# A change to a kernel

A Trainium2 kernel in raw Bass. Each change is traced through the code before it is run; then its result is given, and at the end why.

## The kernel

This version passes the check below. Parts that the changes do not touch are left out, as marked.

~~~python
from contextlib import ExitStack
import numpy as np
import concourse.bass as bass
from concourse import mybir
def gnn_layer(nc, x, src, dst, edge_attr, wm000, wm011, wm101, wm110, lm0, lm1,
              wu000, wu011, wu101, wu110, lu0, lu1, out):
    f32, i32 = mybir.dt.float32, mybir.dt.int32
    ALU, ACT, AX = mybir.AluOpType, mybir.ActivationFunctionType, mybir.AxisListType
    N, D = x.shape
    E = src.shape[0]
    M0, M1 = lm0.shape[0], lm1.shape[0]
    V = 3 * M1
    P = 128
    NB = 25
    B = N // NB
    assert B * NB == N and B <= P and M0 + V == D
    EC = -(-E // P)
    TAIL = E - (P - 1) * EC
    assert 0 < TAIL <= EC
    SC = 17
    NSC = EC // SC
    assert NSC * SC == EC
    REC = 6
    GT = 4
    GE = GT * P
    NG = (E - NB) // GE + NB
    NSLOT = 4
    NT = NG * GT
    DUMP = P * NT
    NPAD = P * EC - E
    GH, GD, GR, GV = 0, D, 2 * D, 2 * D + 3 * M0
    GW = GV + M1
    HALF = GW // 2
    NCH = -(-GW // P)
    GREST = GW - (NCH - 1) * P
    MAGIC = 12582912.0
    FAN_M = M0 + M1
# ... lines 38 to 40 left out
    C0 = M0 * M0 // P
    C1 = M1 * M1 // P
    NC = C0 + C1
    TQ = 4
    NQ = NC // TQ
    VP = 16
    h_dram = nc.dram_tensor("h_dram", (N, D), f32, kind="Internal").ap()
    rec_dram = nc.dram_tensor("rec_dram", (P * NT + NPAD, REC), f32, kind="Internal").ap()
    ctx = ExitStack()
    with ctx:
        def sb(name, shape, dt=f32):
            return ctx.enter_context(nc.sbuf_tensor(name, shape, dt))
        def sem(name):
            return ctx.enter_context(nc.semaphore(name))
        h_sb = sb("h_sb", [B, NB, D])
        hx_sb = sb("hx_sb", [B, NB, D])
        G = sb("G", [P, NB, 2, HALF])
        ident = sb("ident", [P, P])
        Wm = sb("Wm", [P, NCH, D])
        W0 = sb("W0", [P, NC, M0])
        W011 = sb("W011", [M0, M1, M1])
        W101 = sb("W101", [M0, M1, M1])
        L0 = sb("L0", [M0, M0])
        L1 = sb("L1", [V, V])
# ... lines 65 to 71 left out
        HB = (NB + 1) // 2
        ZB = -(-NT * REC // GW)
        early = ExitStack()
        def eb(name, shape, dt=f32):
            return early.enter_context(nc.sbuf_tensor(name, shape, dt))
# ... lines 77 to 90 left out
        stage = eb("stage", [P, 2, SC, REC])
        stage_row = eb("stage_row", [P, 2, SC], i32)
        mv = eb("mv", [B, 4, NB])
        big = early.enter_context(nc.sbuf_tensor("one_hot_blocks", [P, NB + 1, EC], f32))
        scan = early.enter_context(nc.sbuf_tensor("running_places", [P, HB, EC], f32))
        cps = early.enter_context(nc.psum_tensor("count_prefix", [P, 2, NB + 1], f32))
        with early, nc.Block() as block:
            @block.sync
            def _(sp):
                sp.wait_ge(s["edge_memset"], 3)
                for tile, dram in ((src_i, src), (dst_i, dst)):
                    sp.dma_start(tile[0:P - 1, :], dram[0:(P - 1) * EC].rearrange("(p t) -> p t", t=EC)
                                 ).then_inc(s["edges_loaded"], 16)
                    sp.dma_start(tile[P - 1:P, 0:TAIL], dram[(P - 1) * EC:E].rearrange("(p t) -> p t", p=1)
                                 ).then_inc(s["edges_loaded"], 16)
                sp.dma_start(ea[0:P - 1, :, :], edge_attr[0:(P - 1) * EC, :].rearrange("(p t) c -> p t c", t=EC)
                             ).then_inc(s["attrs_loaded"], 16)
                sp.dma_start(ea[P - 1:P, 0:TAIL, :], edge_attr[(P - 1) * EC:E, :].rearrange("(p t) c -> p t c", p=1)
                             ).then_inc(s["attrs_loaded"], 16)
                sp.dma_start(hx_sb[:, :, :], x.rearrange("(b p) f -> p b f", p=B)).then_inc(s["nodes_loaded"], 16)
                sp.wait_ge(s["consts_made"], 1)
                sp.dma_start(rec_dram[0:P * NT, :].rearrange("(p t) c -> p (t c)", p=P),
                             G[:, 0:ZB, :, :].rearrange("p b i f -> p (b i f)")[:, 0:NT * REC]
                             ).then_inc(s["zero_sent"], 16)
                sp.wait_ge(s["weights_zeroed"], 2)
                wl = s["weights_loaded"]
                def rows(r0, n, c0, w):
                    done = 0
                    while done < n:
                        c, p = divmod(r0 + done, P)
                        m = min(n - done, P - p)
                        sp.dma_start(Wm[p:p + m, c, c0:c0 + w.shape[1]], w[done:done + m, :]).then_inc(wl, 16)
                        done += m
                        loads.append(1)
                pass
                rows(GH, M0, 0, lm0)
                rows(GD, M0, 0, wm000[:, 0, :])
                rows(GV, M1, 0, wm110[:, 0, :])
                for k in range(3):
                    rows(GH + M0 + k * M1, M1, M0 + k * M1, lm1)
                    rows(GD + M0 + k * M1, M1, M0 + k * M1, wm101[:, 0, :])
                    rows(GR + k * M0, M0, M0 + k * M1, wm011[:, 0, :])
                    sp.dma_start(L1[k * M1:(k + 1) * M1, k * M1:(k + 1) * M1], lu1).then_inc(wl, 16)
                sp.dma_start(L0[:, :], lu0).then_inc(wl, 16)
                sp.dma_start(W0[:, 0:C0, :], wu000.rearrange("u v w -> (u v) w").rearrange("(c p) w -> p c w", p=P)
                             ).then_inc(wl, 16)
                sp.dma_start(W0[:, C0:NC, :], wu110.rearrange("u v w -> (u v) w").rearrange("(c p) w -> p c w", p=P)
                             ).then_inc(wl, 16)
                sp.dma_start(W011[:, :, :], wu011).then_inc(wl, 16)
                sp.dma_start(W101[:, :, :], wu101.rearrange("u v w -> v u w")).then_inc(wl, 16)
                n_weights.append(len(loads) + 3 + 5)
                sp.wait_ge(s["h_ready"], 2)
                sp.dma_start(h_dram.rearrange("(b p) f -> p b f", p=B), h_sb[:, :, :]).then_inc(s["h_stored"], 16)
                sp.wait_ge(s["h_stored"], 16)
            @block.gpsimd
            def _(pool):
                pool.memset(src_i[96:P, TAIL:EC], N).then_inc(s["edge_memset"], 1)
                pool.memset(dst_i[96:P, TAIL:EC], 0).then_inc(s["edge_memset"], 1)
                pool.memset(ea[96:P, TAIL:EC, :], 0.0).then_inc(s["edge_memset"], 1)
                pool.wait_ge(s["edge_memset"], 3)
                pool.memset(G[:, 0:ZB, :, :], 0.0).then_inc(s["consts_made"], 1)
                pool.memset(ones[:, :], 1.0).then_inc(s["consts_made"], 1)
                pool.memset(lower[:, :], 0.0).then_inc(s["consts_made"], 1)
                pool.memset(ident[:, :], 0.0).then_inc(s["consts_made"], 1)
                pool.wait_ge(s["consts_made"], 4)
                pool.affine_select(out=lower[:, :], in_=lower[:, :], compare_op=ALU.is_ge, fill=1.0,
                                   base=0, pattern=[[-1, P]], channel_multiplier=1).then_inc(s["consts_made"], 1)
                pool.affine_select(out=ident[:, :], in_=ident[:, :], compare_op=ALU.not_equal, fill=1.0,
                                   base=0, pattern=[[-1, P]], channel_multiplier=1).then_inc(s["consts_made"], 1)
                pool.iota(gidx[:, :], pattern=[[1, NG]], base=0, channel_multiplier=0,
                          allow_small_or_imprecise_dtypes=True).then_inc(s["consts_made"], 1)
                pool.wait_ge(s["consts_made"], 7)
                pool.memset(Wm[:, :, :], 0.0).then_inc(s["weights_zeroed"], 1)
                pool.memset(L1[:, :], 0.0).then_inc(s["weights_zeroed"], 1)
                pool.memset(G[:, ZB:NB, :, :], 0.0).then_inc(s["G_zeroed"], 1)
                pool.wait_ge(s["zero_sent"], 16)
                def step(t, slot):
                    pool.wait_ge(s[f"staged{slot}"], 4 * (t // 2 + 1))
                    for j in range(SC):
                        pool.indirect_dma_start(rec_dram, bass.IndirectOffsetOnAxis(ap=stage_row[:, slot, j:j + 1], axis=0),
                                                stage[:, slot, j, :], None).then_inc(s[f"scattered{slot}"], 16)
                with pool.Fori(0, NSC // 2) as i:
                    for slot in range(2):
                        pool.wait_ge(s[f"staged{slot}"], 4 * i + 4)
                        pool.sem_inc(s["scatters_begun"], 1)
                        for j in range(SC):
                            pool.indirect_dma_start(
                                rec_dram, bass.IndirectOffsetOnAxis(ap=stage_row[:, slot, j:j + 1], axis=0),
                                stage[:, slot, j, :], None).then_inc(s[f"scattered{slot}"], 16)
                for t in range(NSC // 2 * 2, NSC):
                    step(t, t % 2)
                pool.wait_ge(s["scattered0"], 16 * SC * ((NSC + 1) // 2))
                pool.wait_ge(s["scattered1"], 16 * SC * (NSC // 2))
            @block.tensor
            def _(pe):
                pe.wait_ge(s["consts_made"], 7)
                pe.wait_ge(s["counts_ready"], 1)
                pe.matmul(cps[:, 0, :], lower[:, :], cnt[:, :], start=True, stop=True)
                pe.matmul(cps[:, 1, :], ones[:, :], cnt[:, :], start=True, stop=True).then_inc(s["prefix_ready"], 1)
# ... lines 190 to 194 left out
                def step(c0, slot, value):
                    act.wait_ge(s[f"scattered{slot}"], value) if value is not None else None
                    cols = bass.ds(c0, SC)
                    act.activation(stage_row[:, slot, :], row_f[:, cols], ACT.Copy).then_inc(s[f"staged{slot}"], 1)
                    act.activation(stage[:, slot, :, 0], local[:, cols], ACT.Copy).then_inc(s[f"staged{slot}"], 1)
                    act.activation(stage[:, slot, :, 1].bitcast(i32), dst_i[:, cols], ACT.Copy
                                   ).then_inc(s[f"staged{slot}"], 1)
                    act.activation(stage[:, slot, :, 2:6], ea[:, cols, :], ACT.Copy).then_inc(s[f"staged{slot}"], 1)
# ... lines 203 to 208 left out
                def scaled(ap, c):
                    act.activation(ap, ap, ACT.Copy, scale=float(c)).then_inc(ws, 1)
# ... lines 211 to 315 left out
        rec = sums.enter_context(nc.sbuf_tensor("rec", [P, NSLOT, GT, REC], f32))
        Z = sums.enter_context(nc.sbuf_tensor("Z", [P, NSLOT, GT, GW], f32))
        O = sums.enter_context(nc.sbuf_tensor("O", [P, NSLOT, GT, B], f32))
        rv = sums.enter_context(nc.sbuf_tensor("rv", [P, 2, GT, 3, M1], f32))
        rs = sums.enter_context(nc.sbuf_tensor("rs", [P, 2, GT, M1], f32))
        nodes = sums.enter_context(nc.sbuf_tensor("node_numbers", [P, B], f32))
        gp = sums.enter_context(nc.psum_tensor("G_part", [P, 2, 2, 512], f32))
# ... lines 323 to 327 left out
        LOOPS, LEFT = divmod(NG, NSLOT)
        rec_rows = rec_dram[0:P * NT, :].rearrange("(p t) c -> p t c", p=P)
        def groups(eng, body):
            with eng.Fori(0, LOOPS) as i:
                for slot in range(NSLOT):
# ... lines 333 to 335 left out
        with sums, nc.Block() as block:
            @block.sync
            def _(sp):
                def load(g, turn, slot):
                    sp.wait_ge(q["G_part_ready"], g + 1)
                    sp.dma_start(rec[:, slot, :, :], rec_rows[:, bass.ds(g * GT, GT), :]).then_inc(rec_in[slot], 16)
                groups(sp, load)
            @block.gpsimd
            def _(pool):
                pool.iota(nodes[:, :], pattern=[[1, B]], base=1, channel_multiplier=0,
                          allow_small_or_imprecise_dtypes=True).then_inc(q["numbers_made"], 1)
                def gather(g, turn, slot):
                    pool.wait_ge(q["G_part_ready"], g + 1)
                    pool.wait_ge(rec_in[slot], turn * 16 + 16)
                    pool.sem_inc(q["gathers_begun"], 1)
                    for j in range(GT):
                        pool.indirect_dma_start(
                            Z[:, slot, j, 0:D], None, h_dram,
                            bass.IndirectOffsetOnAxis(ap=rec[:, slot, j, 1:2].bitcast(i32), axis=0)
                        ).then_inc(gathered[slot], 16)
                groups(pool, gather)
            @block.scalar
            def _(act):
                def dist(g, turn, slot):
                    act.wait_ge(gathered[slot], turn * (16 * GT) + 16 * GT)
                    for j in range(GT):
                        act.activation(Z[:, slot, j, GD:GD + D], Z[:, slot, j, GH:GH + D], ACT.Copy,
                                       scale=rec[:, slot, j, 5:6]).then_inc(q["dist_products"], 1)
                groups(act, dist)
            @block.tensor
            def _(pe):
                pe.sem_inc(q["G_part_ready"], NSLOT)
                def product(g, turn, slot):
                    pe.wait_ge(q["products"], 3 * g + 3)
                    pe.wait_ge(q["dist_products"], GT * g + GT)
                    pe.wait_ge(q["G_added"], g + 1)
                    for j in range(GT):
                        for i in range(2):
                            last = pe.matmul(gp[0:B, slot % 2, i, 0:HALF], O[:, slot, j, :],
                                             Z[:, slot, j, i * HALF:(i + 1) * HALF], start=j == 0, stop=j == GT - 1)
                    last.then_inc(q["G_part_ready"], 1)
                groups(pe, product)
            @block.vector
            def _(dve):
                dve.sem_inc(q["G_added"], 2)
                dve.wait_ge(q["numbers_made"], 1)
                def add(g, slot, at):
                    dve.wait_ge(q["G_part_ready"], g + 1 + NSLOT)
                    dve.wait_ge(q["G_added"], g + 2)
                    dve.tensor_tensor(G[0:B, bass.ds(at, 1), :, :], G[0:B, bass.ds(at, 1), :, :],
                                      gp[0:B, slot % 2:slot % 2 + 1, :, 0:HALF], ALU.add).then_inc(q["G_added"], 1)
                def products(g, turn, slot):
                    c = rec[:, slot, :, :]
                    zs = Z[:, slot, :, :]
                    h = slot % 2
                    dve.wait_ge(rec_in[slot], turn * 16 + 16)
                    dve.wait_ge(q["G_part_ready"], g + 1)
                    dve.tensor_tensor(O[:, slot, :, :], nodes[:, None, :].broadcast_to([P, GT, B]),
                                      c[:, :, 0:1].broadcast_to([P, GT, B]), ALU.is_equal).then_inc(q["products"], 1)
                    dve.wait_ge(gathered[slot], turn * (16 * GT) + 16 * GT)
                    dve.tensor_tensor(rv[:, h, :, :, :], zs[:, :, M0:D].rearrange("p j (k u) -> p j k u", k=3),
                                      c[:, :, 2:5].unsqueeze(3).broadcast_to([P, GT, 3, M1]), ALU.mult
# ... lines 398 to 424 left out
        def ub(name, shape):
            return up.enter_context(nc.sbuf_tensor(name, shape, f32))
        Gs = ub("Gs", [B, 2, GW])
        hs = ub("hs", [B, 2, D])
        GT_ = ub("GT", [P, 2, NCH, B])
        h0T = ub("h0T", [M0, 2, B])
        h1T = ub("h1T", [V, 2, B])
        a_sb = ub("agg", [B, 2, D])
        a0T = ub("a0T", [M0, 2, B])
        C = ub("C", [B, 2, 3, 2 * M1])
        pairs = ub("pairs", [B, 2, NC * P])
        q3 = ub("q3", [B, 3, M1 * M1])
        PT = ub("PT", [P, 2, TQ, B])
        prod = ub("prod", [B, 3, 2 * M1, M1])
        vsum = ub("vsum", [B, 2, 3, M1])
        o1 = ub("o1", [B, 2, V])
        res = ub("res", [B, 2, D])
        psA = up.enter_context(nc.psum_tensor("psA", [P, 512], f32))
        psO = up.enter_context(nc.psum_tensor("psO", [P, 512], f32))
        psT = up.enter_context(nc.psum_tensor("psT", [P, 4, 512], f32))
        psP = up.enter_context(nc.psum_tensor("psP", [P, 2, 512], f32))
        u = {n: sem(n) for n in (
            "block_staged", "staged_free", "trA", "evacA", "C_ready", "T_ready", "T_free",
            "pairs_v", "pairs_p", "p_step", "chunks_tr", "chunks_out", "pt_free", "O_ready", "O_free",
            "prod_done", "vsum_done", "o1_done", "res_done", "store_free", "a_transposes_begun")}
        stored = [sem("stored0"), sem("stored1")]
        def blocks(eng, body):
            with eng.Fori(0, NB // 2) as i:
                for slot in range(2):
                    body(i * 2 + slot, i, slot)
            for b in range(NB // 2 * 2, NB):
                body(b, NB // 2, b % 2)
        out_v = out.rearrange("(b p) f -> p b f", p=B)
        with up, nc.Block() as block:
            @block.scalar
            def _(act):
                act.sem_inc(u["evacA"], 1)
                act.sem_inc(u["chunks_out"], 2)
                def step(b, turn, slot):
                    act.wait_ge(u["staged_free"], b + 1)
                    act.activation(Gs[:, slot, :], G[0:B, bass.ds(b, 1), :, :].rearrange("p b i f -> p (b i f)"),
                                   ACT.Copy).then_inc(u["block_staged"], 1)
                    act.activation(hs[:, slot, :], h_sb[:, bass.ds(b, 1), :].rearrange("p b f -> p (b f)"),
                                   ACT.Copy).then_inc(u["block_staged"], 1)
                    act.wait_ge(u["trA"], 4 * b + 1)
                    act.activation(GT_[:, slot, 0:4, :], psA[:, 0:4 * B].rearrange("p (c n) -> p c n", c=4), ACT.Copy
                                   ).then_inc(u["evacA"], 1)
                    act.wait_ge(u["trA"], 4 * b + 2)
                    act.activation(GT_[0:GREST, slot, 4, :], psA[0:GREST, 0:B], ACT.Copy).then_inc(u["evacA"], 1)
                    act.activation(h0T[:, slot, :], psA[0:M0, B:2 * B], ACT.Copy).then_inc(u["evacA"], 1)
                    act.activation(h1T[:, slot, :], psA[0:V, 2 * B:3 * B], ACT.Copy).then_inc(u["evacA"], 1)
                    act.wait_ge(u["trA"], 4 * b + 3)
                    act.activation(a_sb[:, slot, :], psA[0:B, 0:D], ACT.Copy).then_inc(u["evacA"], 1)
                    act.activation(C[:, slot, :, 0:M1], psA[0:B, M0:D].rearrange("p (k u) -> p k u", k=3), ACT.Copy
                                   ).then_inc(u["evacA"], 1)
                    act.activation(C[:, slot, :, M1:2 * M1], hs[:, slot, M0:D].rearrange("p (k u) -> p k u", k=3),
                                   ACT.Copy).then_inc(u["evacA"], 1)
                    act.wait_ge(u["trA"], 4 * b + 4)
                    act.activation(a0T[:, slot, :], psA[0:M0, 0:B], ACT.Copy).then_inc(u["evacA"], 1)
                    for c in range(NQ):
                        act.wait_ge(u["chunks_tr"], b * NQ + c + 1)
                        act.wait_ge(u["pt_free"], b * NQ + c + 1)
                        act.activation(PT[:, c % 2, :, :], psP[:, c % 2, 0:TQ * B].rearrange("p (c n) -> p c n", c=TQ),
                                       ACT.Copy).then_inc(u["chunks_out"], 1)
                blocks(act, step)
            NEV = 8
            @block.tensor
            def _(pe):
                pe.sem_inc(u["staged_free"], 2)
                pe.sem_inc(u["pt_free"], 2)
                def step(b, turn, slot):
                    idn = ident[0:B, 0:B]
                    pe.wait_ge(u["block_staged"], 2 * b + 2)
                    pe.wait_ge(u["evacA"], NEV * b + 1)
                    for c in range(4):
                        last = pe.transpose(psA[:, c * B:(c + 1) * B], Gs[:, slot, c * P:(c + 1) * P], idn)
                    last.then_inc(u["trA"], 1)
                    pe.wait_ge(u["evacA"], NEV * b + 2)
                    pe.transpose(psA[0:GREST, 0:B], Gs[:, slot, 4 * P:GW], idn)
                    pe.transpose(psA[0:M0, B:2 * B], hs[:, slot, 0:M0], idn)
                    pe.transpose(psA[0:V, 2 * B:3 * B], hs[:, slot, M0:D], idn).then_inc(u["trA"], 1)
                    pe.wait_ge(u["evacA"], NEV * b + 5)
                    for c in range(NCH):
                        k = P if c < NCH - 1 else GREST
                        last = pe.matmul(psA[0:B, 0:D], GT_[0:k, slot, c, :], Wm[0:k, c, :],
                                         start=c == 0, stop=c == NCH - 1)
                    last.then_inc(u["trA"], 1)
                    pe.wait_ge(u["evacA"], NEV * b + 8)
                    pe.sem_inc(u["a_transposes_begun"], 1)
                    pe.transpose(psA[0:M0, 0:B], a_sb[:, slot, 0:M0], idn).then_inc(u["trA"], 1)
                    pe.wait_ge(u["T_free"], b + 1)
                    for i in range(2):
                        pe.matmul(psT[0:B, i, :], h0T[:, slot, :], W011[:, i * 16:(i + 1) * 16, :].rearrange("p v w -> p (v w)"),
                                  start=True, stop=True)
                    pe.wait_ge(u["evacA"], NEV * b + 9)
                    for i in range(2):
                        last = pe.matmul(psT[0:B, 2 + i, :], a0T[:, slot, :],
                                         W101[:, i * 16:(i + 1) * 16, :].rearrange("p v w -> p (v w)"), start=True, stop=True)
                    last.then_inc(u["T_ready"], 1)
                    pe.wait_ge(u["O_free"], b + 1)
                    pe.matmul(psO[0:B, M0:D], h1T[:, slot, :], L1[:, :], start=True, stop=True)
                    pe.matmul(psO[0:B, 0:M0], h0T[:, slot, :], L0[:, :], start=True, stop=False)
                    for c in range(NQ + 1):
                        if c < NQ:
                            if c == 0:
                                pe.wait_ge(u["pairs_v"], b + 1)
                                pe.wait_ge(u["pairs_p"], 2 * b + 3)
                            pe.wait_ge(u["chunks_out"], b * NQ + c + 1)
# ... lines 533 to 536 left out
                            last.then_inc(u["chunks_tr"], 1)
                        if c > 0:
                            e = c - 1
                            pe.wait_ge(u["chunks_out"], b * NQ + e + 3)
                            for m in range(TQ):
                                ch = e * TQ + m
                                last = pe.matmul(psO[0:B, 0:M0], PT[:, e % 2, m, :], W0[:, ch, :],
                                                 start=False, stop=ch == NC - 1)
                            last.then_inc(u["pt_free"], 1)
                    pe.wait_ge(u["pt_free"], b * NQ + NQ + 2)
                    pe.sem_inc(u["O_ready"], 1)
                    pe.sem_inc(u["staged_free"], 1)
                blocks(pe, step)
            @block.gpsimd
            def _(pool):
                pool.sem_inc(u["pairs_p"], 1)
                def step(b, turn, slot):
                    pool.wait_ge(u["evacA"], NEV * b + 8)
                    pool.wait_ge(u["staged_free"], b + 1)
                    a, h = a_sb[:, slot, :], hs[:, slot, :]
                    pool.wait_ge(u["pairs_p"], 2 * b + 1)
                    for k in range(3):
                        lo = M0 + k * M1
                        pool.tensor_tensor(q3[:, k, :].rearrange("p (u v) -> p u v", v=M1),
                                           h[:, lo:lo + M1].unsqueeze(2).broadcast_to([B, M1, M1]),
                                           a[:, None, lo:lo + M1].broadcast_to([B, M1, M1]), ALU.mult
                                           ).then_inc(u["p_step"], 1)
                    dst = pairs[:, slot, C0 * P:NC * P]
                    pool.wait_ge(u["p_step"], 4 * b + 3)
                    pool.tensor_tensor(q3[:, 0, :], q3[:, 0, :], q3[:, 1, :], ALU.add
                                       ).then_inc(u["p_step"], 1)
                    pool.wait_ge(u["p_step"], 4 * b + 4)
                    pool.tensor_tensor(dst, q3[:, 0, :], q3[:, 2, :], ALU.add).then_inc(u["pairs_p"], 1)
                    pool.tensor_tensor(pairs[:, slot, (M0 - VP) * M0:M0 * M0].rearrange("p (u v) -> p u v", v=M0),
                                       h[:, M0 - VP:M0].unsqueeze(2).broadcast_to([B, VP, M0]),
                                       a[:, None, 0:M0].broadcast_to([B, VP, M0]), ALU.mult
                                       ).then_inc(u["pairs_p"], 1)
                blocks(pool, step)
            @block.vector
            def _(dve):
                dve.sem_inc(u["T_free"], 1)
                dve.sem_inc(u["O_free"], 1)
                def finish(b, slot):
                    at = bass.ds(b, 1)
                    dve.wait_ge(u["O_ready"], b + 1)
                    o = res[:, slot, :]
                    dve.tensor_tensor(o1[:, slot, :], psO[0:B, M0:D], vsum[:, slot, :, :].rearrange("p k w -> p (k w)"),
                                      ALU.add).then_inc(u["o1_done"], 1)
                    dve.tensor_tensor(o[:, None, 0:M0], psO[0:B, None, 0:M0], hx_sb[:, at, 0:M0], ALU.add
                                      ).then_inc(u["res_done"], 1)
                    dve.wait_ge(u["o1_done"], b + 1)
                    dve.tensor_tensor(o[:, None, M0:D].rearrange("p b (u k) -> p b u k", k=3),
                                      o1[:, slot, None, :].rearrange("p b (k u) -> p b u k", k=3),
                                      hx_sb[:, at, M0:D].rearrange("p b (u k) -> p b u k", k=3), ALU.add
                                      ).then_inc(u["res_done"], 1)
                    dve.wait_ge(u["res_done"], 2 * b + 2)
                    dve.sem_inc(u["O_free"], 1)
                def step(b, turn, slot):
                    dve.wait_ge(u["evacA"], NEV * b + 8)
                    dve.wait_ge(u["staged_free"], b + 1)
                    a, h = a_sb[:, slot, :], hs[:, slot, :]
                    dve.tensor_tensor(pairs[:, slot, 0:(M0 - VP) * M0].rearrange("p (u v) -> p u v", v=M0),
                                      h[:, 0:M0 - VP].unsqueeze(2).broadcast_to([B, M0 - VP, M0]),
                                      a[:, None, 0:M0].broadcast_to([B, M0 - VP, M0]), ALU.mult
                                      ).then_inc(u["pairs_v"], 1)
                    dve.wait_ge(u["T_ready"], b + 1)
                    for k in range(3):
                        last = dve.tensor_tensor(
                            prod[:, k, :, :], psT[0:B, :, :].rearrange("p i (c w) -> p (i c) w", w=M1),
                            C[:, slot, k, :].unsqueeze(2).broadcast_to([B, 2 * M1, M1]), ALU.mult)
                        last.then_inc(u["prod_done"], 1)
                    dve.wait_ge(u["prod_done"], 3 * b + 3)
                    dve.sem_inc(u["T_free"], 1)
                    dve.tensor_reduce(vsum[:, slot, :, :], prod[:, :, :, :].rearrange("p k c w -> p k w c"), AX.X, ALU.add
                                      ).then_inc(u["vsum_done"], 1)
                    dve.wait_ge(u["vsum_done"], b + 1)
                    dve.wait_ge(u["store_free"], b + 1)
                    finish(b, slot)
                blocks(dve, step)
            @block.sync
            def _(sp):
                def store(b, turn, slot):
                    sp.wait_ge(u["res_done"], 2 * b + 2)
                    sp.dma_start(out_v[:, bass.ds(b, 1), :], res[:, slot, None, :]).then_inc(stored[slot], 16)
                    sp.wait_ge(stored[slot], turn * 16 + 16)
                    sp.sem_inc(u["store_free"], 1)
                sp.sem_inc(u["store_free"], 2)
                blocks(sp, store)
                sp.wait_ge(stored[0], 16 * ((NB + 1) // 2))
                sp.wait_ge(stored[1], 16 * (NB // 2))
_INS = ["x", "src", "dst", "edge_attr_4"] + ["L0_gnn_" + n for n in (
    "wm000", "wm011", "wm101", "wm110", "lm0", "lm1", "wu000", "wu011", "wu101", "wu110", "lu0", "lu1")]
def kernel(**inputs):
# ... lines 630 to 633 left out
    for name in _INS:
        a = np.ascontiguousarray(inputs[name])
        arrays[f"in_{name}"] = a
        args.append(nc.dram_tensor(f"in_{name}", a.shape, mybir.dt.from_np(a.dtype), kind="ExternalInput").ap())
    shape = arrays["in_x"].shape
    args.append(nc.dram_tensor("out", shape, mybir.dt.float32, kind="ExternalOutput").ap())
# ... lines 640 to 643 left out
~~~

## The check

Each version is built for the chip and then run in the instruction-level simulator with its race detector on. The run must end, and the outputs must be finite and agree with the reference within bounds. A version can fail by a data race, a semaphore race, a deadlock, NaN or inf, wrong values, a read of memory that it has not written, or a refusal by the build. The simulator fills memory that was never written with NaN and refuses most reads of bytes that still belong to an earlier tile.

## Change 1, to the kernel above

~~~diff
--- before.py
+++ after.py
@@ -44,6 +44,7 @@
     TQ = 4
     NQ = NC // TQ
     VP = 16
+    VA = 15
     h_dram = nc.dram_tensor("h_dram", (N, D), f32, kind="Internal").ap()
     rec_dram = nc.dram_tensor("rec_dram", (P * NT + NPAD, REC), f32, kind="Internal").ap()
     ctx = ExitStack()
@@ -444,184 +445,241 @@
         psT = up.enter_context(nc.psum_tensor("psT", [P, 4, 512], f32))
         psP = up.enter_context(nc.psum_tensor("psP", [P, 2, 512], f32))
         u = {n: sem(n) for n in (
-            "block_staged", "staged_free", "trA", "evacA", "C_ready", "T_ready", "T_free",
-            "pairs_v", "pairs_p", "p_step", "chunks_tr", "chunks_out", "pt_free", "O_ready", "O_free",
-            "prod_done", "vsum_done", "o1_done", "res_done", "store_free", "a_transposes_begun")}
+            "block_staged", "preparing", "prepared", "T_ready", "products_made", "vsum_ready",
+            "pairs_by_vector", "pairs_by_pool", "pairs_by_scalar", "pool_step",
+            "chunks_transposed", "chunks_copied", "chunks_summed", "o1_ready", "res_ready", "res_stored",
+            "a0_transposes_begun")}
+        NPREP = 8
+        out_v = out.rearrange("(b p) f -> p b f", p=B)
+        PREP_AT = (0, 1, 2, 4)
+        T_AT = 6
         stored = [sem("stored0"), sem("stored1")]
-        def blocks(eng, body):
-            with eng.Fori(0, NB // 2) as i:
+        def pipelined(eng, step):
+            loops = (NB - 2) // 2
+            with eng.Fori(0, loops) as i:
                 for slot in range(2):
-                    body(i * 2 + slot, i, slot)
-            for b in range(NB // 2 * 2, NB):
-                body(b, NB // 2, b % 2)
-        out_v = out.rearrange("(b p) f -> p b f", p=B)
+                    step(i * 2 + slot, slot, i * 2 + slot + 1)
+            for b in range(2 * loops, NB):
+                step(b, b % 2, b + 1 if b + 1 < NB else None)
+        def pairs_free(b):
+            return 1 if isinstance(b, int) and b == 0 else b * NQ - NQ + 2
         with up, nc.Block() as block:
             @block.scalar
             def _(act):
-                act.sem_inc(u["evacA"], 1)
-                act.sem_inc(u["chunks_out"], 2)
-                def step(b, turn, slot):
-                    act.wait_ge(u["staged_free"], b + 1)
+                act.sem_inc(u["chunks_copied"], 2)
+                act.sem_inc(u["prepared"], 1)
+                def stage(b, slot):
                     act.activation(Gs[:, slot, :], G[0:B, bass.ds(b, 1), :, :].rearrange("p b i f -> p (b i f)"),
                                    ACT.Copy).then_inc(u["block_staged"], 1)
                     act.activation(hs[:, slot, :], h_sb[:, bass.ds(b, 1), :].rearrange("p b f -> p (b f)"),
                                    ACT.Copy).then_inc(u["block_staged"], 1)
-                    act.wait_ge(u["trA"], 4 * b + 1)
-                    act.activation(GT_[:, slot, 0:4, :], psA[:, 0:4 * B].rearrange("p (c n) -> p c n", c=4), ACT.Copy
-                                   ).then_inc(u["evacA"], 1)
-                    act.wait_ge(u["trA"], 4 * b + 2)
-                    act.activation(GT_[0:GREST, slot, 4, :], psA[0:GREST, 0:B], ACT.Copy).then_inc(u["evacA"], 1)
-                    act.activation(h0T[:, slot, :], psA[0:M0, B:2 * B], ACT.Copy).then_inc(u["evacA"], 1)
-                    act.activation(h1T[:, slot, :], psA[0:V, 2 * B:3 * B], ACT.Copy).then_inc(u["evacA"], 1)
-                    act.wait_ge(u["trA"], 4 * b + 3)
-                    act.activation(a_sb[:, slot, :], psA[0:B, 0:D], ACT.Copy).then_inc(u["evacA"], 1)
-                    act.activation(C[:, slot, :, 0:M1], psA[0:B, M0:D].rearrange("p (k u) -> p k u", k=3), ACT.Copy
-                                   ).then_inc(u["evacA"], 1)
-                    act.activation(C[:, slot, :, M1:2 * M1], hs[:, slot, M0:D].rearrange("p (k u) -> p k u", k=3),
-                                   ACT.Copy).then_inc(u["evacA"], 1)
-                    act.wait_ge(u["trA"], 4 * b + 4)
-                    act.activation(a0T[:, slot, :], psA[0:M0, 0:B], ACT.Copy).then_inc(u["evacA"], 1)
+                def prepare(b, slot, part):
+                    act.wait_ge(u["preparing"], 4 * b + 1 + part)
+                    def copy(dst, of):
+                        act.activation(dst, of, ACT.Copy).then_inc(u["prepared"], 1)
+                    if part == 0:
+                        copy(GT_[:, slot, 0:4, :], psA[:, 0:4 * B].rearrange("p (c n) -> p c n", c=4))
+                    elif part == 1:
+                        copy(GT_[0:GREST, slot, 4, :], psA[0:GREST, 0:B])
+                        copy(h0T[:, slot, :], psA[0:M0, B:2 * B])
+                        copy(h1T[:, slot, :], psA[0:V, 2 * B:3 * B])
+                    elif part == 2:
+                        copy(a_sb[:, slot, :], psA[0:B, 0:D])
+                        copy(C[:, slot, :, 0:M1], psA[0:B, M0:D].rearrange("p (k u) -> p k u", k=3))
+                        copy(C[:, slot, :, M1:2 * M1], hs[:, slot, M0:D].rearrange("p (k u) -> p k u", k=3))
+                    else:
+                        copy(a0T[:, slot, :], psA[0:M0, 0:B])
+                def pair(b, slot, r):
+                    row = M0 - VP - VA + r
+                    act.activation(pairs[:, slot, row * M0:(row + 1) * M0], a_sb[:, slot, 0:M0], ACT.Copy,
+                                   scale=hs[:, slot, row:row + 1]).then_inc(u["pairs_by_scalar"], 1)
+                def all_pairs(b, slot, rows):
+                    act.wait_ge(u["prepared"], NPREP * b + 8)
+                    for r in rows:
+                        pair(b, slot, r)
+                def step(b, slot, nxt):
                     for c in range(NQ):
-                        act.wait_ge(u["chunks_tr"], b * NQ + c + 1)
-                        act.wait_ge(u["pt_free"], b * NQ + c + 1)
+                        act.wait_ge(u["chunks_transposed"], b * NQ + c + 1)
+                        act.wait_ge(u["chunks_summed"], b * NQ + c + 1)
                         act.activation(PT[:, c % 2, :, :], psP[:, c % 2, 0:TQ * B].rearrange("p (c n) -> p c n", c=TQ),
-                                       ACT.Copy).then_inc(u["chunks_out"], 1)
-                blocks(act, step)
-            NEV = 8
+                                       ACT.Copy).then_inc(u["chunks_copied"], 1)
+                        if nxt is not None:
+                            if c in PREP_AT:
+                                prepare(nxt, 1 - slot, PREP_AT.index(c))
+                            if c >= NQ - VA // 3:
+                                r = 3 * (c - NQ + VA // 3)
+                                all_pairs(nxt, 1 - slot, range(r, r + 3))
+                    if not isinstance(b, int) or b + 2 < NB:
+                        stage(b + 2, slot)
+                stage(0, 0)
+                for part in range(4):
+                    prepare(0, 0, part)
+                all_pairs(0, 0, range(VA))
+                stage(1, 1)
+                pipelined(act, step)
             @block.tensor
             def _(pe):
-                pe.sem_inc(u["staged_free"], 2)
-                pe.sem_inc(u["pt_free"], 2)
-                def step(b, turn, slot):
-                    idn = ident[0:B, 0:B]
-                    pe.wait_ge(u["block_staged"], 2 * b + 2)
-                    pe.wait_ge(u["evacA"], NEV * b + 1)
-                    for c in range(4):
-                        last = pe.transpose(psA[:, c * B:(c + 1) * B], Gs[:, slot, c * P:(c + 1) * P], idn)
-                    last.then_inc(u["trA"], 1)
-                    pe.wait_ge(u["evacA"], NEV * b + 2)
-                    pe.transpose(psA[0:GREST, 0:B], Gs[:, slot, 4 * P:GW], idn)
-                    pe.transpose(psA[0:M0, B:2 * B], hs[:, slot, 0:M0], idn)
-                    pe.transpose(psA[0:V, 2 * B:3 * B], hs[:, slot, M0:D], idn).then_inc(u["trA"], 1)
-                    pe.wait_ge(u["evacA"], NEV * b + 5)
-                    for c in range(NCH):
-                        k = P if c < NCH - 1 else GREST
-                        last = pe.matmul(psA[0:B, 0:D], GT_[0:k, slot, c, :], Wm[0:k, c, :],
-                                         start=c == 0, stop=c == NCH - 1)
-                    last.then_inc(u["trA"], 1)
-                    pe.wait_ge(u["evacA"], NEV * b + 8)
-                    pe.sem_inc(u["a_transposes_begun"], 1)
-                    pe.transpose(psA[0:M0, 0:B], a_sb[:, slot, 0:M0], idn).then_inc(u["trA"], 1)
-                    pe.wait_ge(u["T_free"], b + 1)
+                pe.sem_inc(u["chunks_summed"], 2)
+                idn = ident[0:B, 0:B]
+                def prepare(b, slot, part):
+                    if part == 0:
+                        pe.wait_ge(u["block_staged"], 2 * b + 2)
+                        pe.wait_ge(u["prepared"], NPREP * b + 1)
+                        for c in range(4):
+                            last = pe.transpose(psA[:, c * B:(c + 1) * B], Gs[:, slot, c * P:(c + 1) * P], idn)
+                    elif part == 1:
+                        pe.wait_ge(u["prepared"], NPREP * b + 2)
+                        pe.transpose(psA[0:GREST, 0:B], Gs[:, slot, 4 * P:GW], idn)
+                        pe.transpose(psA[0:M0, B:2 * B], hs[:, slot, 0:M0], idn)
+                        last = pe.transpose(psA[0:V, 2 * B:3 * B], hs[:, slot, M0:D], idn)
+                    elif part == 2:
+                        pe.wait_ge(u["prepared"], NPREP * b + 5)
+                        for c in range(NCH):
+                            k = P if c < NCH - 1 else GREST
+                            last = pe.matmul(psA[0:B, 0:D], GT_[0:k, slot, c, :], Wm[0:k, c, :],
+                                             start=c == 0, stop=c == NCH - 1)
+                    else:
+                        pe.wait_ge(u["prepared"], NPREP * b + 8)
+                        pe.sem_inc(u["a0_transposes_begun"], 1)
+                        last = pe.transpose(psA[0:M0, 0:B], a_sb[:, slot, 0:M0], idn)
+                    last.then_inc(u["preparing"], 1)
+                def first_products(b, slot):
+                    pe.wait_ge(u["products_made"], 3 * b + 1)
+                    pe.wait_ge(u["prepared"], NPREP * b + 9)
                     for i in range(2):
-                        pe.matmul(psT[0:B, i, :], h0T[:, slot, :], W011[:, i * 16:(i + 1) * 16, :].rearrange("p v w -> p (v w)"),
-                                  start=True, stop=True)
-                    pe.wait_ge(u["evacA"], NEV * b + 9)
+                        pe.matmul(psT[0:B, i, :], h0T[:, slot, :],
+                                  W011[:, i * 16:(i + 1) * 16, :].rearrange("p v w -> p (v w)"), start=True, stop=True)
                     for i in range(2):
                         last = pe.matmul(psT[0:B, 2 + i, :], a0T[:, slot, :],
-                                         W101[:, i * 16:(i + 1) * 16, :].rearrange("p v w -> p (v w)"), start=True, stop=True)
+                                         W101[:, i * 16:(i + 1) * 16, :].rearrange("p u w -> p (u w)"),
+                                         start=True, stop=True)
                     last.then_inc(u["T_ready"], 1)
-                    pe.wait_ge(u["O_free"], b + 1)
-                    pe.matmul(psO[0:B, M0:D], h1T[:, slot, :], L1[:, :], start=True, stop=True)
-                    pe.matmul(psO[0:B, 0:M0], h0T[:, slot, :], L0[:, :], start=True, stop=False)
+                def linear(b, slot):
+                    pe.wait_ge(u["res_ready"], 2 * b + 1)
+                    o = psO[0:B, slot * D:(slot + 1) * D]
+                    pe.matmul(o[:, M0:D], h1T[:, slot, :], L1[:, :], start=True, stop=True)
+                    pe.matmul(o[:, 0:M0], h0T[:, slot, :], L0[:, :], start=True, stop=False)
+                def step(b, slot, nxt):
+                    linear(b, slot)
+                    pe.wait_ge(u["pairs_by_vector"], b + 1)
+                    pe.wait_ge(u["pairs_by_scalar"], VA * b + VA)
+                    pe.wait_ge(u["pairs_by_pool"], 2 * b + 3)
                     for c in range(NQ + 1):
                         if c < NQ:
-                            if c == 0:
-                                pe.wait_ge(u["pairs_v"], b + 1)
-                                pe.wait_ge(u["pairs_p"], 2 * b + 3)
-                            pe.wait_ge(u["chunks_out"], b * NQ + c + 1)
+                            pe.wait_ge(u["chunks_copied"], b * NQ + c + 1)
                             for m in range(TQ):
                                 ch = c * TQ + m
                                 last = pe.transpose(psP[:, c % 2, m * B:(m + 1) * B],
                                                     pairs[:, slot, ch * P:(ch + 1) * P], idn)
-                            last.then_inc(u["chunks_tr"], 1)
+                            last.then_inc(u["chunks_transposed"], 1)
+                        if nxt is not None and c in PREP_AT:
+                            prepare(nxt, 1 - slot, PREP_AT.index(c))
+                        if nxt is not None and c == T_AT:
+                            first_products(nxt, 1 - slot)
                         if c > 0:
-                            e = c - 1
-                            pe.wait_ge(u["chunks_out"], b * NQ + e + 3)
+                            pe.wait_ge(u["chunks_copied"], b * NQ + c + 2)
                             for m in range(TQ):
-                                ch = e * TQ + m
-                                last = pe.matmul(psO[0:B, 0:M0], PT[:, e % 2, m, :], W0[:, ch, :],
+                                ch = (c - 1) * TQ + m
+                                last = pe.matmul(psO[0:B, slot * D:slot * D + M0], PT[:, (c - 1) % 2, m, :], W0[:, ch, :],
                                                  start=False, stop=ch == NC - 1)
-                            last.then_inc(u["pt_free"], 1)
-                    pe.wait_ge(u["pt_free"], b * NQ + NQ + 2)
-                    pe.sem_inc(u["O_ready"], 1)
-                    pe.sem_inc(u["staged_free"], 1)
-                blocks(pe, step)
+                            last.then_inc(u["chunks_summed"], 1)
+                for part in range(4):
+                    prepare(0, 0, part)
+                first_products(0, 0)
+                pipelined(pe, step)
             @block.gpsimd
             def _(pool):
-                pool.sem_inc(u["pairs_p"], 1)
-                def step(b, turn, slot):
-                    pool.wait_ge(u["evacA"], NEV * b + 8)
-                    pool.wait_ge(u["staged_free"], b + 1)
+                pool.sem_inc(u["pairs_by_pool"], 1)
+                def make_pairs(b, slot):
+                    pool.wait_ge(u["prepared"], NPREP * b + 8)
+                    pool.wait_ge(u["chunks_summed"], pairs_free(b))
+                    pool.wait_ge(u["pairs_by_pool"], 2 * b + 1)
                     a, h = a_sb[:, slot, :], hs[:, slot, :]
-                    pool.wait_ge(u["pairs_p"], 2 * b + 1)
                     for k in range(3):
                         lo = M0 + k * M1
                         pool.tensor_tensor(q3[:, k, :].rearrange("p (u v) -> p u v", v=M1),
                                            h[:, lo:lo + M1].unsqueeze(2).broadcast_to([B, M1, M1]),
                                            a[:, None, lo:lo + M1].broadcast_to([B, M1, M1]), ALU.mult
-                                           ).then_inc(u["p_step"], 1)
-                    dst = pairs[:, slot, C0 * P:NC * P]
-                    pool.wait_ge(u["p_step"], 4 * b + 3)
-                    pool.tensor_tensor(q3[:, 0, :], q3[:, 0, :], q3[:, 1, :], ALU.add
-                                       ).then_inc(u["p_step"], 1)
-                    pool.wait_ge(u["p_step"], 4 * b + 4)
-                    pool.tensor_tensor(dst, q3[:, 0, :], q3[:, 2, :], ALU.add).then_inc(u["pairs_p"], 1)
+                                           ).then_inc(u["pool_step"], 1)
+                    pool.wait_ge(u["pool_step"], 4 * b + 3)
+                    pool.tensor_tensor(q3[:, 0, :], q3[:, 0, :], q3[:, 1, :], ALU.add).then_inc(u["pool_step"], 1)
+                    pool.wait_ge(u["pool_step"], 4 * b + 4)
+                    pool.tensor_tensor(pairs[:, slot, C0 * P:NC * P], q3[:, 0, :], q3[:, 2, :], ALU.add
+                                       ).then_inc(u["pairs_by_pool"], 1)
                     pool.tensor_tensor(pairs[:, slot, (M0 - VP) * M0:M0 * M0].rearrange("p (u v) -> p u v", v=M0),
                                        h[:, M0 - VP:M0].unsqueeze(2).broadcast_to([B, VP, M0]),
                                        a[:, None, 0:M0].broadcast_to([B, VP, M0]), ALU.mult
-                                       ).then_inc(u["pairs_p"], 1)
-                blocks(pool, step)
+                                       ).then_inc(u["pairs_by_pool"], 1)
+                def step(b, slot, nxt):
+                    if nxt is not None:
+                        make_pairs(nxt, 1 - slot)
+                make_pairs(0, 0)
+                pipelined(pool, step)
             @block.vector
             def _(dve):
-                dve.sem_inc(u["T_free"], 1)
-                dve.sem_inc(u["O_free"], 1)
+                dve.sem_inc(u["products_made"], 1)
+                dve.sem_inc(u["res_ready"], 3)
+                dve.sem_inc(u["vsum_ready"], 1)
+                def make_pairs(b, slot):
+                    dve.wait_ge(u["prepared"], NPREP * b + 8)
+                    dve.wait_ge(u["chunks_summed"], pairs_free(b))
+                    rows = M0 - VP - VA
+                    dve.tensor_tensor(pairs[:, slot, 0:rows * M0].rearrange("p (u v) -> p u v", v=M0),
+                                      hs[:, slot, 0:rows].unsqueeze(2).broadcast_to([B, rows, M0]),
+                                      a_sb[:, slot, None, 0:M0].broadcast_to([B, rows, M0]), ALU.mult
+                                      ).then_inc(u["pairs_by_vector"], 1)
+                def second_products(b, slot):
+                    dve.wait_ge(u["T_ready"], b + 1)
+                    dve.wait_ge(u["vsum_ready"], b + 1)
+                    for k in range(3):
+                        dve.tensor_tensor(
+                            prod[:, k, :, :], psT[0:B, :, :].rearrange("p i (c w) -> p (i c) w", w=M1),
+                            C[:, slot, k, :].unsqueeze(2).broadcast_to([B, 2 * M1, M1]), ALU.mult
+                        ).then_inc(u["products_made"], 1)
+                def vector_sums(b, slot):
+                    dve.wait_ge(u["products_made"], 3 * b + 4)
+                    dve.tensor_reduce(vsum[:, slot, :, :], prod[:, :, :, :].rearrange("p k c w -> p k w c"), AX.X, ALU.add
+                                      ).then_inc(u["vsum_ready"], 1)
                 def finish(b, slot):
                     at = bass.ds(b, 1)
-                    dve.wait_ge(u["O_ready"], b + 1)
-                    o = res[:, slot, :]
-                    dve.tensor_tensor(o1[:, slot, :], psO[0:B, M0:D], vsum[:, slot, :, :].rearrange("p k w -> p (k w)"),
-                                      ALU.add).then_inc(u["o1_done"], 1)
-                    dve.tensor_tensor(o[:, None, 0:M0], psO[0:B, None, 0:M0], hx_sb[:, at, 0:M0], ALU.add
-                                      ).then_inc(u["res_done"], 1)
-                    dve.wait_ge(u["o1_done"], b + 1)
+                    o, ps = res[:, slot, :], psO[0:B, slot * D:(slot + 1) * D]
+                    dve.wait_ge(u["chunks_summed"], NQ * b + NQ + 2)
+                    dve.wait_ge(u["res_stored"], b + 1)
+                    dve.wait_ge(u["vsum_ready"], b + 2)
+                    dve.tensor_tensor(o1[:, slot, :], ps[:, M0:D], vsum[:, slot, :, :].rearrange("p k w -> p (k w)"),
+                                      ALU.add).then_inc(u["o1_ready"], 1)
+                    dve.tensor_tensor(o[:, None, 0:M0], ps[:, None, 0:M0], hx_sb[:, at, 0:M0], ALU.add
+                                      ).then_inc(u["res_ready"], 1)
+                    dve.wait_ge(u["o1_ready"], b + 1)
                     dve.tensor_tensor(o[:, None, M0:D].rearrange("p b (u k) -> p b u k", k=3),
                                       o1[:, slot, None, :].rearrange("p b (k u) -> p b u k", k=3),
                                       hx_sb[:, at, M0:D].rearrange("p b (u k) -> p b u k", k=3), ALU.add
-                                      ).then_inc(u["res_done"], 1)
-                    dve.wait_ge(u["res_done"], 2 * b + 2)
-                    dve.sem_inc(u["O_free"], 1)
-                def step(b, turn, slot):
-                    dve.wait_ge(u["evacA"], NEV * b + 8)
-                    dve.wait_ge(u["staged_free"], b + 1)
-                    a, h = a_sb[:, slot, :], hs[:, slot, :]
-                    dve.tensor_tensor(pairs[:, slot, 0:(M0 - VP) * M0].rearrange("p (u v) -> p u v", v=M0),
-                                      h[:, 0:M0 - VP].unsqueeze(2).broadcast_to([B, M0 - VP, M0]),
-                                      a[:, None, 0:M0].broadcast_to([B, M0 - VP, M0]), ALU.mult
-                                      ).then_inc(u["pairs_v"], 1)
-                    dve.wait_ge(u["T_ready"], b + 1)
-                    for k in range(3):
-                        last = dve.tensor_tensor(
-                            prod[:, k, :, :], psT[0:B, :, :].rearrange("p i (c w) -> p (i c) w", w=M1),
-                            C[:, slot, k, :].unsqueeze(2).broadcast_to([B, 2 * M1, M1]), ALU.mult)
-                        last.then_inc(u["prod_done"], 1)
-                    dve.wait_ge(u["prod_done"], 3 * b + 3)
-                    dve.sem_inc(u["T_free"], 1)
-                    dve.tensor_reduce(vsum[:, slot, :, :], prod[:, :, :, :].rearrange("p k c w -> p k w c"), AX.X, ALU.add
-                                      ).then_inc(u["vsum_done"], 1)
-                    dve.wait_ge(u["vsum_done"], b + 1)
-                    dve.wait_ge(u["store_free"], b + 1)
-                    finish(b, slot)
-                blocks(dve, step)
+                                      ).then_inc(u["res_ready"], 1)
+                def step(b, slot):
+                    second_products(b, slot)
+                    if not isinstance(b, int) or b > 0:
+                        finish(b - 1, 1 - slot)
+                    vector_sums(b, slot)
+                    if not isinstance(b, int) or b + 1 < NB:
+                        make_pairs(b + 1, 1 - slot)
+                make_pairs(0, 0)
+                step(0, 0)
+                loops = (NB - 2) // 2
+                with dve.Fori(0, loops) as i:
+                    for n in range(2):
+                        step(i * 2 + n + 1, 1 - n)
+                for b in range(2 * loops + 1, NB):
+                    step(b, b % 2)
+                finish(NB - 1, (NB - 1) % 2)
             @block.sync
             def _(sp):
-                def store(b, turn, slot):
-                    sp.wait_ge(u["res_done"], 2 * b + 2)
+                sp.sem_inc(u["res_stored"], 2)
+                def store(b, slot, nxt):
+                    sp.wait_ge(u["res_ready"], 2 * b + 5)
                     sp.dma_start(out_v[:, bass.ds(b, 1), :], res[:, slot, None, :]).then_inc(stored[slot], 16)
-                    sp.wait_ge(stored[slot], turn * 16 + 16)
-                    sp.sem_inc(u["store_free"], 1)
-                sp.sem_inc(u["store_free"], 2)
-                blocks(sp, store)
+                    sp.wait_ge(stored[slot], (b - slot) * 8 + 16)
+                    sp.sem_inc(u["res_stored"], 1)
+                pipelined(sp, store)
                 sp.wait_ge(stored[0], 16 * ((NB + 1) // 2))
                 sp.wait_ge(stored[1], 16 * (NB // 2))
 _INS = ["x", "src", "dst", "edge_attr_4"] + ["L0_gnn_" + n for n in (
~~~

### Trace

1. Hunks.
- Hunk 1 adds `VA = 15`.
- Hunk 2, set-up: semaphores renamed; `O_free`, `O_ready`, `T_free`, `staged_free` removed; `NPREP = 8`, `PREP_AT = (0, 1, 2, 4)`, `T_AT = 6`, `pipelined`, `pairs_free` added.
- Scalar: `stage`, `prepare`, new `pair` rows into `pairs`.
- Tensor: preparation of block b+1 inside block b; `psO` split by slot, still one `[P, 512]` tensor.
- Pool: `make_pairs` one block ahead.
- Vector: `finish(b - 1)` moved into step b.
- Sync: new waits on `res_ready` and `stored`.

2. Shapes. `psT` banks hold 16 x M1 = 512 columns, so M1 = 32, V = 96. `h0T` is `[M0, 2, B]`, and `NCH` must be 5 (four chunks plus `GREST`). With M0 = 64: D = 160, GW = 320 + 192 + 32 = 544, NCH = 5, GREST = 32. With M0 = 128: GW = 864, NCH = 7, which does not fit. So M0 = 64 is taken. Then C0 = 32, C1 = 8, NC = 40, NQ = 10. `psO` is 512 fp32, one 2 KiB bank. Slot 0 takes columns 0..159 and slot 1 takes 160..319, both in that bank on partitions 0..B-1.

3. Loop shape. loops = 23 // 2 = 11, b = 0..21 in the loop, then 22, 23, 24 with nxt None at 24. Vector: step(0), loop b = 1..22 with slot 1-n (b=1 slot 1, b=2 slot 0), then 23, 24, `finish(24, 0)`. In the scalar loop `stage(b + 2)` reaches 23, then 24 at b = 22. Every index stays within 0..24.

4. `prepared` counts. Start 1; parts add 1, 3, 3, 1. After block b's parts: 8b+2, 8b+5, 8b+8, 8b+9. Tensor waits 8b+1, +2, +5, +8, and +9 in `first_products`. Each equals the total after the scalar copies that free `psA`, and the scalar side waits `preparing >= 4b+1+part`. `psA` therefore alternates strictly between the two engines.

5. Scalar pair rows. Vector writes rows 0..32 (64-16-15 = 33), scalar rows 33..47, pool rows 48..63. In `step`, `c >= 10 - 5` gives r = 0, 3, 6, 9, 12: fifteen rows. The wait `prepared >= 8*nxt + 8` covers `a_sb`, written at c = 2. The operands are SBUF with a `[B,1]` fp32 scale, the same form as `scale=rec[:, slot, j, 5:6]`, and legal for ScalarE. Can these writes hit `pairs[1-slot]` while block b-1's transposes read it? Scalar has waited `chunks_transposed >= 10b + c + 1`, later than all of block b-1's. That closes it. Tensor waits `pairs_by_scalar >= 15b + 15`, the exact total.

6. `pairs_free(b)` = 10b - 8. `chunks_summed` starts at 2 and reaches 10(b-2)+12 = 10b - 8 after block b-2's last matmuls. For b = 1 it is 2, met at once, and slot 1 is unused. The reuse of `pairs` by vector and pool is ordered.

7. Deadlock in the interleave? Tensor step 0: c=0 transposes, then `prepare(1, part 0)` needs `block_staged >= 4` (`stage(1, 1)` precedes the scalar loop) and `prepared >= 9`. At c=1, part 1 needs 10, given by scalar after its c=0 copy. The matmuls for chunk 0 need `chunks_copied >= 3`, given. Scalar c=2 needs `chunks_summed >= 3`, from those matmuls. At c=6 `first_products(1)` needs `products_made >= 4`, given by `second_products(0)`, which needs only `T_ready >= 1`. No cycle appears on these trips, and later trips shift by constants.

8. `res_ready`. Start 3, two per `finish`. After finish(b): 2b+5, which the store waits for. `stored[slot] >= (b - slot)*8 + 16`: b=0 16, b=1 16, b=2 32, b=24 208 = 16*13. Right. `linear(b)` waits `2b + 1`, the total after finish(b-2). It does not wait for finish(b-1). The old code waited `O_free >= b + 1`, given only after the previous block's reads of `psO`.

9. Does anything else keep `linear(b)` apart from `finish(b-1)`? Take b = 1. Vector `finish(0, 0)` waits `chunks_summed >= 12`, raised by the last matmul of step 0. It then reads `ps[:, M0:D]` and `ps[:, None, 0:M0]`, columns 0..159 of `psO`. On the tensor queue the next instructions after that same matmul are `linear(1, 1)`: wait `res_ready >= 3`, true from the start, then two matmuls into columns 224..319 and 160..223 of the same bank and partitions. Both sides are released by the same event, and no semaphore joins them. The wait `pairs_by_vector >= 2` comes after `linear`, and `make_pairs(1)` was issued in vector step 0, before `finish(0)`, so it orders nothing here. The accumulating matmuls of step 1 into `psO[0:B, 160:224]` follow with the same exposure. The first wait that could depend on later vector work is `products_made >= 7` at c=6, and `second_products(1)` precedes `finish(0)` on the vector queue, so that also misses it.

10. Is a different column range safe? The Trainium skill, "PSUM — Partial Sum Buffer", states that two engines on one bank and quadrant collide even at disjoint addresses, with an error status and wrong data for the reader, and that guarding must go by bank, not by address. A tensor write and a vector read in the `psO` bank, unordered, is that case. It recurs for every b from 1 to 24: at b = 12 the wait is 25, the total after finish(10), while finish(11) is free to run; at b = 24 the wait is 49, after finish(22).

11. Written-bits in the shared bank. `linear` clears the bank's bits twice with `start=True`; the second sets its own 64 columns, and the chunk matmuls add onto them. The other slot's group has ended in matmul program order, and its data stays. The `psA`, `psT`, `psP` matmuls target other tensors. The sums are right apart from the collision.

12. Remaining places. `psT`: `first_products(b)` waits 3b+1, after `second_products(b-1)`. `prod`: `vsum_ready >= b + 1` follows the reduce of b-1. `h1T[slot]`, rewritten for b+2, follows `preparing` increments later than `linear(b)`. `hs[slot]` is overwritten by `stage(b + 2)` after chunk 9 of block b is transposed, which followed all three pair waits. `a_sb[1-slot]` readers for block b-1 finished likewise. `C[1-slot]` is written at c=2 of step b with no wait on `second_products(b-1)`; the chain runs through `products_made >= 3b + 1` in `first_products(b)`, issued in step b-1, then later `preparing` increments, so it closes. `vsum[slot]` and `o1` reuse pass through `o1_ready` and `res_stored` waits on the vector queue. The bodies left out in the earlier phases are untouched.

13. Weighing. Counts, indices and operands close, and no deadlock shows. One fault stands: `linear(1, 1)` writes the `psO` bank while `finish(0, 0)` reads it, with no ordering on any schedule. It is first met at the end of block 0. The forecast is a data race in the form of a PSUM bank conflict; a pass would need the detector to track addresses only.

Verdict before the run: it fails with a data race (chance of passing: 12 in 100).

### Result

The version failed with a data race.

~~~text
PsumBankConflict: PSUM bank conflict (core 0): DVE READ(psO) and the earlier PE WRITE(psO) both use PSUM bank 1, partitions 0-31, and nothing orders them: the earlier instruction is PE instruction #1095 and engine DVE is only synchronized with PE instructions through #1094.
Prior Instruction I-1799 :  PE Matmult wait:S[res_ready]>=R[PE_tmp_1796] out=[dt.float32@psO_set+224:[[512, 125], [1, 96]]] in=[dt.float32@L1_set:[[96, 96], [1, 96]], dt.float32@h1T_set+125:[[250, 96], [1, 125]]] start_tensor_calc=True stop_tensor_calc=True tile_size=(128, 128) tile_position=(0, 0) 
Current Instruction I-2501 : DVE TensorTensor wait:S[vsum_ready]>=R[DVE_tmp_2485] out=[dt.float32@o1_set:[[192, 125], [1, 96]]] in=[dt.float32@psO_set+64:[[512, 125], [1, 96]], dt.float32@vsum_set:[[192, 125], [1, 96]]] op=AluOpType.add  update:S[o1_ready]++1
~~~

## Trying a fix

Step 9 found it: PE #1095, the `L1` matmul of `linear(1, 1)` at `psO_set+224`, and the DVE add of `finish(0, 0)` at `psO_set+64` share bank 1, unordered. The wait must cover `finish(b - 1)`; the four `psum_tensor` calls already fill eight banks.

~~~diff
--- before.py
+++ after.py
@@ -556,5 +556,5 @@
                     last.then_inc(u["T_ready"], 1)
                 def linear(b, slot):
-                    pe.wait_ge(u["res_ready"], 2 * b + 1)
+                    pe.wait_ge(u["res_ready"], 2 * b + 3)
                     o = psO[0:B, slot * D:(slot + 1) * D]
                     pe.matmul(o[:, M0:D], h1T[:, slot, :], L1[:, :], start=True, stop=True)
~~~

`res_ready` starts at 3 and reaches 2b + 3 with both increments of `finish(b - 1)`, so every write of block b to `psO` follows those reads. The new risk is a deadlock, but `finish(b - 1)` needs only `T_ready`, sums, stores and chunks from work before `linear(b)`, and block 0 starts at 3. The other banks' counts close. A hidden semaphore race remains possible but less likely than a pass. Chance of passing: 90 in 100.

The patched version passed the check.

The run confirms that the wait for `finish(b - 1)` is enough in the simulator, and step 7's interleave still ends; the patched version was not run on a chip. The patch cures the fault. It gives up the overlap that the column split of `psO` was meant to allow, and it also holds chunk 0's transposes, which do not touch `psO`, behind that wait. Calling `linear` at `c == 1`, before the accumulating matmuls, is another place.

## Why change 1 failed

The deciding rule is from the Trainium skill, "PSUM — Partial Sum Buffer": TensorE and VectorE may not use one bank and quadrant at the same time, even at disjoint columns. Before the change, `pe.wait_ge(u["O_free"], b + 1)` kept the previous block's reads ahead of these matmuls.

By that page, when the two accesses overlap in time on a chip, the run ends with status 1004 and the colliding reads mostly return wrong data (not run).

The trace in hindsight. Steps 8 to 10 decided it: the count, the missing order and the bank rule.

Step 7 has one false word: `second_products(0)` "needs only `T_ready >= 1`". It also waits `vsum_ready >= 1`, met by the opening `sem_inc`, so the no-cycle finding stands.

Step 2 inferred M0 = 64 and M1 = 32 from the slices in the code, because the input shapes were not printed; the message's offsets and width confirm them. Step 13's doubt about address-only tracking is settled: the detector reports by bank and partitions. The recurrence for b = 2 to 24 in step 10 was not shown by a run of its own. The patched version's pass shows no second fault that the check can catch behind the first.

To carry over. When a PSUM tensor is double-buffered by column range, check whether both slots lie in one 2 KiB bank and share a 32-partition quadrant. If they do, any two engines' accesses to that bank and quadrant need an order, whichever slot each one uses. Here the matmul into one slot needs a wait that covers VectorE's reads of the other slot.
